# A change to a kernel

A Trainium2 kernel in raw Bass. Each change is traced through the code before it is run; then its result is given, and at the end why.

## The inputs

From the reference program:

~~~python
kernel_name = 'mk_hybrid_d2_jaxref_r8_0ae144'
~~~

The reference program's inputs, by name, type and shape:

~~~text
L0_attn_a_hidden_states: float32 [8, 256, 256]
L0_attn_a_Wq: float32 [2048, 256]
L0_attn_a_Wk: float32 [2048, 256]
L0_attn_a_Wv: float32 [2048, 256]
L0_attn_a_Wg: float32 [2048, 256]
L0_attn_a_Wo: float32 [256, 2048]
L0_attn_a_Ws1: float32 [16, 256]
L0_attn_a_Ws2: float32 [1024, 16]
L0_attn_a_bs2: float32 [1024]
L0_attn_a_g_norm_weight: float32 [128]
L0_attn_b_norm_w: float32 [256]
L0_attn_b_in_proj_w: float32 [3072, 256]
L0_attn_b_in_proj_b: float32 [3072]
L0_attn_b_conv_w: float32 [1536, 1, 4]
L0_attn_b_conv_b: float32 [1536]
L0_attn_b_x_proj_w: float32 [3096, 1536]
L0_attn_b_x_proj_b: float32 [3096]
L0_attn_b_A_log: float32 [24]
L0_attn_b_log2_alpha_base: float32 [24]
L0_attn_b_log2_beta: float32 [24]
L0_attn_b_surprise_ema: float32 [24]
L0_attn_b_out_proj_w: float32 [256, 1536]
L0_attn_b_out_proj_b: float32 [256]
L0_attn_b_res_gate: float32 [1]
L0_ffn_w_gate_up: float32 [2048, 256]
L0_ffn_w_proj: float32 [256, 1024]
L1_attn_a_qkv: float32 [256, 768]
L1_attn_a_o_proj: float32 [256, 256]
L1_attn_a_gamma: float32 [256]
L1_attn_a_beta: float32 [256]
L1_attn_b_w_q: float32 [256, 2048]
L1_attn_b_w_kv: float32 [256, 1024]
L1_attn_b_w_dense: float32 [2048, 256]
L1_ffn_gate_w: float32 [64, 256]
L1_ffn_w1: float32 [64, 176, 256]
L1_ffn_w2: float32 [64, 256, 176]
L1_ffn_w3: float32 [64, 176, 256]
L1_ffn_sw1: float32 [352, 256]
L1_ffn_sw2: float32 [256, 352]
L1_ffn_sw3: float32 [352, 256]
~~~

## The kernel

This version passes the check below. Parts that the changes do not touch are left out, as marked.

~~~python
from contextlib import ExitStack
import concourse.bass as bass
from concourse import mybir
F32 = mybir.dt.float32
BF16 = mybir.dt.bfloat16
F32R = mybir.dt.float32r
U32 = mybir.dt.uint32
I32 = mybir.dt.int32
ALU = mybir.AluOpType
ACT = mybir.ActivationFunctionType
AX = mybir.AxisListType
P = 128
BATCH, SEQ, D = 8, 256, 256
TILES = BATCH * SEQ // P
KD = D // P
TPB = SEQ // P
EPS_LN = 1e-5
EPS_F32 = 1.1920929e-07
def ds(i, n):
# ... lines 20 to 26 stand in the diff
        return self.n
    def wait(self, n):
        self.engine.wait_ge(self.sem, self.base + n)
# ... lines 30 to 49 stand in the diff
    def __init__(self, nc, layer):
        self.nc, self.layer, self.stack, self.sems = nc, layer, ExitStack(), []
    def __enter__(self):
        return self
    def __exit__(self, *e):
# ... lines 55 to 69 left out
class Shared:
    def __init__(self, s):
        self.x = s.sb("x", [P, TILES, D])
        self.xT = s.sb("xT", [P, KD, TILES * P])
# ... lines 74 to 76 left out
        self.minus_half = s.sb("minus_half", [P, TILES])
        self.ssm_norm_w, self.gamma, self.beta = (s.sb(n, [P, KD]) for n in ("ssm_norm_w", "gamma", "beta"))
def setup_block(nc, g, a, x_in, load=None):
    with Scope(nc, "setup") as s:
        loaded, made, own = s.sem("x_loaded"), s.sem("constants_made"), s.sem("pool_steps")
        with nc.Block() as block:
            @block.sync
            def _(sp):
                for h in range(4):
                    t = slice(h * TILES // 4, (h + 1) * TILES // 4)
# ... lines 87 to 94 left out
            def _(pool):
# ... lines 96 to 99 left out
                nc.gpsimd.affine_select(out=g.ident[:], in_=g.ident[:], compare_op=ALU.not_equal, fill=1.0,
                                        base=0, pattern=[[-1, P]], channel_multiplier=1).then_inc(made, 1)
                nc.gpsimd.affine_select(out=g.upper[:], in_=g.ones[:], compare_op=ALU.is_ge, fill=0.0,
                                        base=0, pattern=[[1, P]], channel_multiplier=-1).then_inc(made, 1)
                pool.wait_ge(made, 2)
def norm_block(nc, g, layer, second=None, scale=None, bias=None, residual=False, keep=None, load=None, make=None):
    with Scope(nc, f"{layer}_norm") as s:
        stats = s.sb("stats", [P, TILES, 6])
        work = s.sb("work", [P, 8, TILES])
# ... lines 109 to 124 left out
        with nc.Block() as block:
            @block.sync
            def _(sp):
                if load:
                    load(sp)
# ... lines 130 to 140 stand in the diff
                st.done(nc.vector.tensor_tensor(tmp2, stats[:, :, 2], stats[:, :, 5], ALU.add))
                st.mark(nc.vector.tensor_scalar(mean, mean, 0.5, None, ALU.mult))
                st.done(nc.vector.tensor_tensor(tmp, tmp, tmp, ALU.mult))
                st.done(nc.vector.scalar_tensor_tensor(out=tmp, in0=tmp, scalar=D / 4.0, in1=tmp2,
                                                       op0=ALU.mult, op1=ALU.add))
# ... lines 146 to 152 stand in the diff
                        if pool_works:
                            dve.wait_ge(added[i], r)
                        first = nc.vector.tensor_scalar(xn[i][:], g.x[:, ds(t, 1), :].rearrange("p a c -> p (a c)"),
                                                        mean[:, ds(t, 1)], rstd[:, ds(t, 1)],
                                                        ALU.subtract, ALU.mult)
                        if second is None:
                            first.then_inc(xn_ready[i], 1)
                        else:
                            first.then_inc(xn_half[i], 1)
# ... lines 162 to 167 stand in the diff
                    make(pool)
                pool.wait_ge(var_ready, 1)
                nc.gpsimd.tensor_tensor(rstd, ve, g.minus_half[:], ALU.pow).then_inc(rstd_ready, 1)
                if second is not None:
                    st = Steps(pool, pool_steps)
                    pool.wait_ge(rstd_ready, 1)
                    st.done(nc.gpsimd.tensor_tensor(ratio, rstd, rstd, ALU.mult))
                    st.done(nc.gpsimd.tensor_tensor(ratio, ratio, tmp, ALU.mult))
# ... lines 176 to 182 stand in the diff
                            if residual:
                                xt = g.x[:, ds(t, 1), :].rearrange("p a c -> p (a c)")
                                nc.gpsimd.tensor_tensor(xt, xt, xn[i][:], ALU.add).then_inc(added[i], 1)
# ... lines 186 to 201 stand in the diff
                    act.wait_ge(turned[i], r + 1)
                    if scale is None:
                        nc.scalar.activation(g.xT[:, :, ds((r * 2 + i) * P, P)], ps[i][:], ACT.Copy).then_inc(stored[i], KD)
                        return
                    for k in range(KD):
# ... lines 207 to 211 left out
                with act.Fori(1, TILES // 2) as r:
                    for i in range(2):
                        keep(r, i)
                for i in range(2):
                    act.wait_ge(stored[i], KD * TILES // 2)
def wait(engine, sem, value):
    if not (isinstance(value, int) and value <= 0):
        engine.wait_ge(sem, value)
# ... lines 220 to 228 left out
def attn_a_layer(nc, g, a):
    with Scope(nc, "attn_a") as s:
# ... lines 231 to 234 left out
        s1 = s.sb("s1", [17, TILES * P])
# ... lines 236 to 293 left out
def attn_a_block(nc, g, a, s, w, wo, ws2, s1, cos, sin, mask, smask):
# ... lines 295 to 332 left out
    oss_scaled = sems("oss_scaled")
    eps_o, eps_set = s.sb("eps_o", [P, TPB]), s.sem("eps_set")
    y_out, y_added, x_copied, x_half = (s.sem(n) for n in ("y_out", "y_added", "x_copied", "x_half"))
    dve_steps, act_steps = s.sem("dve_steps"), s.sem("act_steps")
    rounds = BATCH * PAIRS
# ... lines 338 to 350 stand in the diff
        step(rounds, 0, True, False, False)
    def head(n, u):
        return (n // BATCH) * 2 + u
    assert PAIR_W == BATCH * DA
    with nc.Block() as block:
        @block.sync
        def _(sp):
            def round_(n, p, tail, back, front):
                m, q = n + 1, 1 - p
                if front:
                    wait(sp, w_low, m - 1)
                    sp.dma_start(stage[q][:], a["w_qkvg"][:, ds(((m // BATCH + 1) % PAIRS) * PAIR_W + (m % BATCH) * DA, DA)]
                                 .rearrange("(k p) n -> p k n", p=P)).then_inc(w_staged[q], 16)
            run(sp, round_)
        @block.tensor
        def _(pe):
            mm, tr = nc.tensor.matmul, nc.tensor.transpose
            def round_(n, p, tail, back, front):
# ... lines 369 to 422 left out
                def turn_qv(u):
# ... lines 424 to 426 left out
                    elif tail:
# ... lines 428 to 651 left out
        def _(pool):
# ... lines 653 to 666 left out
            def round_(n, p, tail, back, front):
                m, q = n + 1, 1 - p
                def add_halves(u, t):
                    pool.wait_ge(roped[t][u], m + 1)
                    nc.gpsimd.tensor_tensor(m1[t][u][:], m1[t][u][:], m2[t][u][:], ALU.add).then_inc(added[t][u], 1)
                def rstd(u):
                    pool.wait_ge(oss_ready[u], n + 1)
                    nc.gpsimd.tensor_tensor(oss[u][:], oss[u][:], eps_o[:], ALU.add).then_inc(oss_scaled[u], 1)
                    pool.wait_ge(oss_scaled[u], n + 1)
                    nc.gpsimd.tensor_tensor(orstd[u][:], oss[u][:], g.minus_half[:, 0:TPB], ALU.pow).then_inc(rstd_ready[u], 1)
                if front and not (isinstance(n, int) and n + 2 >= rounds):
                    for u in two:
                        wait(pool, proj_out[1][u], m)
                    copy_x(n + 2, p)
                if front:
                    for t in range(TPB):
                        wait(pool, proj_out[t][1], m)
                    split_w(m, q)
                if front:
                    add_halves(0, 0)
                    add_halves(0, 1)
                    add_halves(1, 0)
                if back:
                    rstd(0)
                    rstd(1)
                if front:
                    add_halves(1, 1)
# ... lines 694 to 698 left out
GROUP = 64
def ternary_block(nc, g, layer, w_in, groups, rows, wT):
    width = w_in.shape[1]
    W = rows * width
    per = W // GROUP
    KW = width // P
    two = range(2)
    with Scope(nc, layer) as s:
        w32, wb, pos, sign, hat = ([s.sb(f"{n}{i}", [P, W], dt) for i in two] for n, dt in (
            ("w32_", F32), ("wb", BF16), ("magnitude", F32), ("sign", F32), ("hat", F32)))
        mag, scl32, thr = ([s.sb(f"{n}{i}", [P, per]) for i in two] for n in ("mag", "scl32_", "thr"))
        scl = [s.sb(f"scl{i}", [P, per], BF16) for i in two]
# ... lines 711 to 718 left out
        def spread(t):
            return t[:].unsqueeze(2).to_broadcast([P, per, GROUP])
# ... lines 721 to 791 left out
def ternary_ffn_block(nc, g, layer, guT, wpT, reloaded=None):
# ... lines 793 to 795 left out
    rounds = TOKENS // NT
    two = range(2)
    with Scope(nc, layer) as s:
# ... lines 799 to 812 left out
        with nc.Block() as block:
# ... lines 814 to 856 left out
                def round_(n, p, back, front):
                    m, q = n + 1, 1 - p
                    if not front:
                        return
                    for j in range(CH + 1):
                        if j < CH:
                            act.wait_ge(gateup_ready, m * CH + j + 1)
                            wait(act, h_ready, m * CH + j - 1)
                            nc.scalar.activation(th[j % 2][:], gate[j % 2][:], ACT.Tanh, scale=0.5).then_inc(tanh_ready, 1)
                        if j >= 1:
                            act.wait_ge(h_ready, m * CH + j)
                            if j == 1:
                                wait(act, y_ready, (m - 1) * NU)
                            nc.scalar.activation(hh[q][:, j - 1, :], h[(j - 1) % 2][:], ACT.Copy).then_inc(high_ready, 1)
                            wait(act, summed, m * (CH - 1) + (max(j - 3, 1) if j >= 3 else 0))
                            nc.scalar.activation(sq[(j - 1) % 2][:], h[(j - 1) % 2][:], ACT.Square).then_inc(squared, 1)
# ... lines 873 to 875 left out
                def round_(n, p, back, front):
                    m, q = n + 1, 1 - p
                    for j in range(CH):
                        if front and j:
                            pool.wait_ge(squared, m * CH + j + 1)
                            if j == 1:
                                wait(pool, ss_ready, m - 1)
                            else:
                                pool.wait_ge(summed, m * (CH - 1) + j - 1)
                            nc.gpsimd.tensor_tensor(acc[q][:], sq[0][:] if j == 1 else acc[q][:], sq[j % 2][:], ALU.add).then_inc(summed, 1)
                        if back and j == 3:
                            pool.wait_ge(ss_copied, n + 1)
                            for i in two:
                                wait(pool, y_added[i], n * 2)
                            nc.gpsimd.tensor_tensor(inv[:], ssum[:], g.minus_half[:, 0:NU], ALU.pow).then_inc(inv_ready, 1)
                pipelined(pool, rounds, round_)
            @block.vector
            def _(dve):
# ... lines 894 to 927 left out
                for i in two:
                    dve.wait_ge(y_added[i], TILES // 2)
# ... lines 930 to 949 left out
def conv_block(nc, g, a, s, xm, half):
# ... lines 951 to 969 left out
    dve_steps = s.sem("dve_steps")
    rounds = CM // 2
    with nc.Block() as block:
        @block.sync
        def _(sp):
# ... lines 975 to 987 stand in the diff
                        pe.wait_ge(ps_kept[i][t], r)
                        at = half * HT + t * NT
                        for k in range(KD):
# ... lines 991 to 1001 stand in the diff
                    for t in two:
                        act.wait_ge(ps_out[i][0] if t == 0 else mm_done[i], r + 1)
                        nc.scalar.activation(xp[i][:, 2 * t:2 * t + 2, PAD:], ps[i][t][:].rearrange("p (b n) -> p b n", b=2),
                                             ACT.Identity, bias=bias_now[i][:]).then_inc(ps_kept[i][t], 1)
                for i in two:
# ... lines 1007 to 1012 stand in the diff
                nc.gpsimd.memset(xp[i][:, :, 0:PAD], 0.0).then_inc(padded, 1)
            pool.wait_ge(small, 48)
            def copy_bias(r, i):
                wait(pool, conv_done[i], r)
                nc.gpsimd.tensor_copy(bias_now[i][:], bias[:, ds(r * 2 + i, 1)]).then_inc(bias_copied[i], 1)
            def split(r, i):
                high, low = (part[:, ds(r * 2 + i, 1), :].rearrange("p a c -> p (a c)") for part in xm)
                x = xg[i][:].rearrange("p b n -> p (b n)")
                pool.wait_ge(gated[i], r + 1)
                nc.gpsimd.tensor_copy(high, x).then_inc(high_done[i], 1)
                pool.wait_ge(high_done[i], r + 1)
                carry(nc, g, carriers[i], r)
# ... lines 1025 to 1035 stand in the diff
                pool.wait_ge(low_done[i], rounds)
        @block.vector
        def _(dve):
            st = Steps(dve, dve_steps)
            V = nc.vector
# ... lines 1041 to 1054 left out
                        st.done(ins)
                    else:
                        ins.then_inc(conv_done[i], 1)
            def gate(r, i):
                dve.wait_ge(th_done[i], r + 1)
# ... lines 1060 to 1072 stand in the diff
    M2 = 2 * HM
    NT = 512
    w = s.sb("w", [P, CM, M2])
    b = s.sb("b", [M2, 1])
    hv = s.sb("head_values", [P, 4, HM])
# ... lines 1078 to 1161 left out
def scan_block(nc, g, a, s, xm, surprise, ab, half):
# ... lines 1163 to 1208 left out
    rounds = CM * HB
    def run(engine, step, per_round=None, steps=None):
        for n in range(-1, HB - 1):
            step(n, n % 2, n >= 1, n >= 0, True, n == HB - 2)
        with engine.Fori(1, CM) as c:
            if steps:
                steps.enter(c - 1, HB * per_round)
# ... lines 1216 to 1223 left out
    with nc.Block() as block:
        @block.sync
        def _(sp):
# ... lines 1227 to 1245 left out
            with sp.Fori(2, CM + 1) as c:
# ... lines 1247 to 1251 left out
        def _(pool):
# ... lines 1253 to 1262 left out
            def split_low(pair, k):
                pool.wait_ge(w_high[k], pair + 1)
                G.tensor_tensor(group(ws[1], k), group(wx, k), group(ws[0], k), ALU.subtract).then_inc(w_low[k], 1)
            def round_(n, p, tail, back, front, split):
# ... lines 1267 to 1287 left out
                if front and not (isinstance(n, int) and n + 2 >= rounds):
# ... lines 1289 to 1298 left out
        def _(pe):
            mm, tr = nc.tensor.matmul, nc.tensor.transpose
            pe.wait_ge(loaded, 5 * 16)
            def round_(n, p, tail, back, front, split):
                m, q = n + 1, 1 - p
                def project_bc(k):
# ... lines 1305 to 1314 left out
                    elif k % GS == GS - 1:
# ... lines 1316 to 1406 left out
        def _(act):
# ... lines 1408 to 1410 left out
            def split_high(pair, k, used, count):
                act.wait_ge(wx_loaded[k], (pair + 1) * 16)
# ... lines 1413 to 1416 left out
            def round_(n, p, tail, back, front, split):
                m, q = n + 1, 1 - p
                if tail:
                    act.wait_ge(yzT_out, n)
                    F(yzT[:], pY[:, 0:SEQ], ACT.Copy).then_inc(yzT_kept, 1)
                if back:
                    act.wait_ge(g_ready, n + 1)
                    F(q2[:], q1[:], ACT.Tanh).then_inc(gt_ready, 1)
                if split:
                    split_high(m // HB + 1, 0, wx_used[0], m + 1)
                if front:
                    act.wait_ge(z_kept, m + 1)
                    F(zth[:], zt[:], ACT.Tanh, scale=0.5).then_inc(z_tanh, 1)
                if split:
                    split_high(m // HB + 1, 1, wx_used[1], m + 1)
                if front:
                    act.wait_ge(bc_out, m + 1)
                    act.wait_ge(bias_copied, m + 1)
                    bias = [bias_now[q][:, h:h + 1] for h in range(2)]
                    st.mark(F(BC[q][:, 0, :], pBC[q][:, 0, :], ACT.Identity, bias=bias[0]))
                    F(BC[q][:, 1, :], pBC[q][:, 1, :], ACT.Identity, bias=bias[1]).then_inc(bc_kept, 1)
                    st.mark(F(sq[q][:, 0, :], pBC[q][:, 0, :], ACT.Square, bias=bias[0]))
                    F(sq[q][:, 1, :], pBC[q][:, 1, :], ACT.Square, bias=bias[1]).then_inc(bc_squared, 1)
                    act.wait_ge(xt_out, m + 1)
                    F(xt[q][:], pG[:], ACT.Copy).then_inc(xt_kept, 1)
                if split:
                    split_high(m // HB + 1, 2, bc_out, m + 1)
# ... lines 1444 to 1509 left out
def small_attn_layer(nc, g, a):
    with Scope(nc, "small") as s:
# ... lines 1512 to 1518 left out
        def make(pool):
            nc.gpsimd.memset(neg[:], 0.0).then_inc(made, 1)
            pool.wait_ge(made, 1)
            nc.gpsimd.affine_select(out=neg[:], in_=neg[:], compare_op=ALU.is_ge, fill=-1e30,
                                    base=0, pattern=[[-1, P]], channel_multiplier=1).then_inc(made, 1)
        norm_block(nc, g, "small", second=EPS_LN, scale=g.gamma, bias=g.beta, residual=True, load=load, make=make)
        small_attn_block(nc, g, s, wqkv, wo, neg, loaded, made)
def small_attn_block(nc, g, s, wqkv, wo, neg, loaded, made):
    two = range(2)
    def per(name, shape):
        return [s.sb(f"{name}{u}", shape) for u in two]
    xc = per("xc", [P, KD, SEQ])
    qkT = per("qkT", [P, 4, SEQ])
    v = per("v", [P, TPB, D])
    sm = per("sm", [P, 3, P])
    pr = per("pr", [P, 3, P])
    pT = per("pT", [P, 3, P])
    cT = per("cT", [P, KD, SEQ])
    nmax, esum, rs = (per(n, [P, TPB]) for n in ("nmax", "esum", "rs"))
# ... lines 1538 to 1544 left out
     pr_ready, pT_out, pT_kept, c_out, c_kept, y_out, y_added) = (sems(n) for n in (
         "x_copied", "q_out", "q_kept", "k_out", "k_kept", "v_out", "v_kept", "s_out", "s_masked", "max_ready",
         "exp_ready", "pr_ready", "pT_out", "pT_kept", "c_out", "c_kept", "y_out", "y_added"))
    dve_steps, act_steps = s.sem("dve_steps"), s.sem("act_steps")
    rounds = BATCH // 2
# ... lines 1550 to 1564 stand in the diff
                        for e in range(2):
                            for k in range(KD):
                                c = (2 * half + e) * P
                                last = mm(QK[u][:, e, :], wqkv[:, k, c:c + P], g.xT[:, k, ds((r * 2 + u) * SEQ, SEQ)],
                                          start=(k == 0), stop=(k == KD - 1))
# ... lines 1570 to 1599 left out
                    last.then_inc(c_out[u], 1)
                for u in two:
                    pe.wait_ge(c_kept[u], r + 1)
                    for t in range(TPB):
                        for e in range(2):
# ... lines 1605 to 1615 stand in the diff
                    F(qkT[u][:, 0:2, :], QK[u][:], ACT.Copy, scale=D ** -0.5).then_inc(q_kept[u], 1)
                    act.wait_ge(k_out[u], r + 1)
                    F(qkT[u][:, 2:4, :], QK[u][:], ACT.Copy).then_inc(k_kept[u], 1)
                    act.wait_ge(v_out[u], r + 1)
                    act.wait_ge(c_out[u], r)
# ... lines 1621 to 1625 left out
                      accum_out=esum[u][:, 1:2]).then_inc(exp_ready[u], 1)
                for u in two:
                    act.wait_ge(pT_out[u], r + 1)
                    F(pT[u][:], M[u][:], ACT.Copy).then_inc(pT_kept[u], 1)
                for u in two:
# ... lines 1631 to 1642 stand in the diff
                    st.mark(V.tensor_tensor(sm[u][:, 0, :], M[u][:, 0, :], neg[:], ALU.add))
                    st.mark(V.tensor_scalar(sm[u][:, 1, :], M[u][:, 1, :], 0.0, None, ALU.add))
                    st.done(V.tensor_tensor(sm[u][:, 2, :], M[u][:, 2, :], neg[:], ALU.add))
                    st.mark(V.tensor_reduce(nmax[u][:, 0:1], sm[u][:, 0, :], AX.X, ALU.max, negate=True))
                    V.tensor_reduce(nmax[u][:, 1:2], sm[u][:, 1:3, :], AX.XY, ALU.max, negate=True).then_inc(max_ready[u], 1)
                for u in two:
                    dve.wait_ge(exp_ready[u], r + 1)
                    st.done(V.reciprocal(rs[u][:], esum[u][:]))
                    st.mark(V.tensor_scalar(pr[u][:, 0, :], pr[u][:, 0, :], rs[u][:, 0:1], None, ALU.mult))
                    V.tensor_scalar(pr[u][:, 1:3, :], pr[u][:, 1:3, :], rs[u][:, 1:2], None, ALU.mult).then_inc(pr_ready[u], 1)
                for u in two:
                    dve.wait_ge(y_out[u], r + 1)
# ... lines 1655 to 1660 stand in the diff
HS = 2 * HE
TOKENS = BATCH * SEQ
SKIP = 65536.0
SUMS = 2
def moe_layer(nc, g, a, layer, dram):
    xn_rows, buf, x_rows = dram
    with Scope(nc, layer) as s:
# ... lines 1668 to 1670 left out
        with Scope(nc, f"{layer}_first") as f:
            xn = f.sb("xn", [P, TILES, D])
# ... lines 1673 to 1693 left out
def route_block(nc, g, a, layer, xn, xn_rows, x_rows, buf, weights):
    U = TILES // 2
    HU = U // 2
    two = range(2)
    with Scope(nc, layer) as s:
# ... lines 1699 to 1714 left out
        before = s.sb("before", [P, U + 1, NE])
# ... lines 1716 to 1727 left out
        with nc.Block() as block:
            @block.sync
            def _(sp):
# ... lines 1731 to 1735 left out
                for rows in x_rows[1:]:
                    sp.dma_start(rows.rearrange("(t p) d -> p t d", p=P), zrow[:].unsqueeze(1).to_broadcast([P, TILES + 1, D])).then_inc(stored, 16)
# ... lines 1738 to 1745 left out
            def _(pool):
# ... lines 1747 to 1753 left out
                G.affine_select(out=strict[:], in_=g.ones[:], compare_op=ALU.is_gt, fill=0.0, base=0,
                                pattern=[[1, P]], channel_multiplier=-1).then_inc(tables, 1)
                G.iota(iota_e[:], pattern=[[0, U], [1, NE]], base=0, channel_multiplier=0,
                       allow_small_or_imprecise_dtypes=True).then_inc(tables, 1)
                G.iota(tok[:], pattern=[[P, U]], base=0, channel_multiplier=1,
                       allow_small_or_imprecise_dtypes=True).then_inc(tables, 1)
                G.iota(empty[:, :, 0:1], pattern=[[1, CAP], [1, 1]], base=TOKENS, channel_multiplier=0,
# ... lines 1761 to 1769 left out
                pool.wait_ge(scattered, 16 * TILES * TOPK)
            @block.tensor
            def _(pe):
# ... lines 1773 to 1775 left out
                for r in two:
# ... lines 1777 to 1783 left out
                        wait(pe, lt_kept, n)
                        for u in range(HU):
                            last = nc.tensor.transpose(Lt[:, u, :], lT[:, u * P:(u + 1) * P], g.ident[:])
                        last.then_inc(lt_out, 1)
                    pe.wait_ge(mask_ready, r + 1)
# ... lines 1789 to 1797 stand in the diff
                for r in two:
                    for h in two:
                        n = r * 2 + h
                        act.wait_ge(logits_out, n + 1)
                        wait(act, lt_out, n)
                        nc.scalar.activation(lT[0:NE, :], L[:], ACT.Copy).then_inc(logits_kept, 1)
                        act.wait_ge(lt_out, n + 1)
                        wait(act, exp_asked, r)
# ... lines 1806 to 1813 stand in the diff
                V = nc.vector
                dve.wait_ge(tables, 4)
                for r in two:
                    dve.wait_ge(lt_kept, 2 * r + 2)
                    st.done(V.tensor_reduce(nm[:], lg[:], AX.X, ALU.max))
# ... lines 1819 to 1865 left out
                                                   op0=ALU.mult, op1=ALU.add))
                    st.wait(st.n)
                    st.done(V.scalar_tensor_tensor(out=ssl[:], in0=keepf[:], scalar=-SKIP, in1=gsl[:],
                                                   op0=ALU.mult, op1=ALU.add))
                    st.done(V.tensor_scalar(ssl[:], ssl[:], SKIP, None, ALU.add))
# ... lines 1871 to 1879 stand in the diff
        rows = s.sb("rows", [NE, CAP, 2])
        ps = s.ps("ps", [P, 2, NE])
        loaded, turned, kept = s.sem("loaded"), s.sem("turned"), s.sem("kept")
        with nc.Block() as block:
            @block.sync
# ... lines 1885 to 1898 left out
def shared_expert(nc, g, a, layer, s):
# ... lines 1900 to 1916 left out
    def gate_up(pe, c):
        pe.wait_ge(loaded, 64)
        for j, (at, size) in enumerate(parts):
            i = j % 2
            pe.wait_ge(h_ready, c * CH + (j - 1 if j >= 2 else 0))
            for bank, first in ((gate[i], at), (up[i], HS + at)):
                for k in range(KD):
                    last = nc.tensor.matmul(bank[0:size, :], w13[:, k, first:first + size], g.xT[:, k, ds(c * NT, NT)],
# ... lines 1925 to 1957 left out
def experts_block(nc, g, a, layer, xn_rows, idx, gate, x_rows, weights):
    U = EU
    rounds = NE // U
    two, four = range(2), range(U)
    HB = HE - P
    with Scope(nc, layer) as s:
# ... lines 1964 to 1979 left out
        W = [s.ps(f"W{u}", [P, 2, P]) for u in two]
        Yp = [s.ps(f"Y{u}", [P, D]) for u in two]
        def per(name, n=U):
            return [s.sem(f"{name}{u}") for u in range(n)]
        gathered = [per(f"gathered{p}_") for p in two]
        x_out, x_kept, h_out, th_ready, hh_ready, w_out, w_kept, y_out, y_kept, stored = (
            per(n) for n in ("x_out", "x_kept", "h_out", "th_ready", "hh_ready",
                             "w_out", "w_kept", "y_out", "y_kept", "stored"))
        dve_steps, act_steps = s.sem("dve_steps"), s.sem("act_steps")
# ... lines 1989 to 2001 stand in the diff
            return count * (U // 2) + u // 2
        with nc.Block() as block:
            @block.sync
            def _(sp):
# ... lines 2006 to 2012 stand in the diff
                            sp.wait_ge(y_out[u], n + 1)
                            weights.load2(n + 2, p, u)
                run(sp, round_)
                for u in four:
                    sp.wait_ge(stored[u], 16 * rounds)
            @block.gpsimd
            def _(pool):
# ... lines 2020 to 2040 left out
                            out=x_rows[u % SUMS], out_offset=bass.IndirectOffsetOnAxis(ap=to[:, u:u + 1], axis=0),
                            in_=out[u][:], in_offset=None, compute_op=ALU.add).then_inc(stored[u], 16)
                def round_(n, p, back, front):
                    if not back:
                        gather(0, 0)
# ... lines 2046 to 2052 stand in the diff
            @block.tensor
            def _(pe):
                mm, tr = nc.tensor.matmul, nc.tensor.transpose
                def round_(n, p, back, front):
                    m, q = n + 1, 1 - p
# ... lines 2058 to 2100 left out
                def round_(n, p, back, front):
                    m, q = n + 1, 1 - p
                    for u in four:
                        b = u % 2
                        if front:
                            act.wait_ge(x_out[u], m + 1)
                            if u >= 2:
                                act.wait_ge(h_out[u - 2], m + 1)
                            else:
                                wait(act, h_out[u + 2], m)
                            F(xeT[b][:], X[b][:], ACT.Copy).then_inc(x_kept[u], 1)
                        if back:
                            act.wait_ge(w_out[u], n + 1)
                            if u >= 2:
                                act.wait_ge(y_out[u - 2], n + 1)
                            else:
                                wait(act, y_out[u + 2], n)
                            st.mark(F(hTa[b][:], W[b][:, 0, :], ACT.Copy))
                            F(hTb[b][:], W[b][0:HB, 1, :], ACT.Copy).then_inc(w_kept[u], 1)
                        if front:
                            act.wait_ge(h_out[u], m + 1)
                            if u >= 2:
                                act.wait_ge(hh_ready[u - 2], m + 1)
                            else:
                                wait(act, hh_ready[u + 2], m)
                            F(th[b][:], H[b][:, 0:HE], ACT.Tanh, scale=0.5).then_inc(th_ready[u], 1)
# ... lines 2127 to 2131 left out
                def round_(n, p, back, front):
                    m, q = n + 1, 1 - p
                    for u in four:
                        b = u % 2
                        if back:
                            dve.wait_ge(y_out[u], n + 1)
                            wait(dve, stored[u], n * 16)
                            V.tensor_scalar(out[u][:], Yp[b][:], gate[:, ds(n * U + u, 1)], None, ALU.mult).then_inc(y_kept[u], 1)
                        if front:
                            dve.wait_ge(th_ready[u], m + 1)
                            st.done(V.scalar_tensor_tensor(out=sg[b][:], in0=th[b][:], scalar=1.0, in1=H[b][:, 0:HE],
                                                           op0=ALU.add, op1=ALU.mult))
                            wait(dve, w_out[u], m - 1)
                            V.tensor_tensor(hh[q][u][:], sg[b][:], H[b][:, HE:2 * HE], ALU.mult).then_inc(hh_ready[u], 1)
                run(dve, round_, U, st)
def sum_block(nc, g, layer, x_rows):
    QT = TILES // 4
    with Scope(nc, layer) as s:
        part = [s.sb(f"part{i}", [P, TILES, D]) for i in range(SUMS - 1)]
# ... lines 2151 to 2169 left out
def gqa_layer(nc, g, a):
    with Scope(nc, "gqa") as s:
# ... lines 2172 to 2185 left out
        def make(pool):
            nc.gpsimd.memset(neg[:], 0.0).then_inc(made, 1)
            pool.wait_ge(made, 1)
            nc.gpsimd.affine_select(out=neg[:], in_=neg[:], compare_op=ALU.is_ge, fill=-1e30,
                                    base=0, pattern=[[-1, P]], channel_multiplier=1).then_inc(made, 1)
# ... lines 2191 to 2193 left out
def gqa_block(nc, g, s, wq, wkv, wd, neg, idb, loaded, made):
# ... lines 2195 to 2217 left out
        "s_out", "max_ready", "exp_ready", "pn_ready", "pT_out", "pT_kept", "c_out", "c_kept"))
    q_out, q_kept, qT_out, qT_kept = ([s.sem(f"{n}{t}") for t in range(TPB)] for n in ("q_out", "q_kept", "qT_out", "qT_kept"))
    kv_out, kv_kept, kT_out, kT_kept, y_out, y_added, x_copied = (s.sem(n) for n in (
        "kv_out", "kv_kept", "kT_out", "kT_kept", "y_out", "y_added", "x_copied"))
    dve_steps, act_steps = s.sem("dve_steps"), s.sem("act_steps")
# ... lines 2223 to 2235 stand in the diff
        @block.tensor
        def _(pe):
            mm, tr = nc.tensor.matmul, nc.tensor.transpose
            pe.wait_ge(loaded, 7 * 16)
            pe.wait_ge(made, 3)
# ... lines 2241 to 2394 left out
        def _(dve):
# ... lines 2396 to 2401 left out
            def round_(n, p, back, front):
                if not back:
                    return
                def row_max(h):
                    dve.wait_ge(s_out[h], n + 1)
                    st.mark(V.tensor_reduce(nmax[h][:, 0:1], M[h][:, 0, :], AX.X, ALU.max, negate=True))
                    V.tensor_reduce(nmax[h][:, 1:2], M[h][:, 1:3, :], AX.XY, ALU.max, negate=True).then_inc(max_ready[h], 1)
                def normalise(h):
                    dve.wait_ge(exp_ready[h], n + 1)
                    st.done(V.reciprocal(rs[h][:], esum[h][:]))
                    st.mark(V.tensor_scalar(pn[h][:, 0, :], pr[h][:, 0, :], rs[h][:, 0:1], None, ALU.mult))
                    V.tensor_scalar(pn[h][:, 1:3, :], pr[h][:, 1:3, :], rs[h][:, 1:2], None, ALU.mult).then_inc(pn_ready[h], 1)
                def keep_pT(h):
                    dve.wait_ge(pT_out[h], n + 1)
                    V.tensor_copy(pT[h][:], M[h][:]).then_inc(pT_kept[h], 1)
                for h in heads:
                    row_max(h)
                for pair in ((0, 1), (2, 3)):
                    for h in pair:
                        normalise(h)
                    for h in pair:
                        keep_pT(h)
                dve.wait_ge(y_out, n + 1)
                xt = g.x[:, ds((n // NG) * TPB, TPB), :]
                V.tensor_tensor(xt, xt, Y[:], ALU.add).then_inc(y_added, 1)
# ... lines 2427 to 2429 left out
        def _(pool):
# ... lines 2431 to 2436 left out
            def round_(n, p, back, front):
                m = n + 1
                if front and not (isinstance(n, int) and n + 2 >= rounds):
                    wait(pool, q_out[1], m)
                    wait(pool, kv_out, m)
                    copy_x(n + 2, p)
# ... lines 2443 to 2559 left out
~~~

## The check

Each version is built for the chip and then run in the instruction-level simulator with its race detector on. The run must end, and the outputs must be finite and agree with the reference within bounds. A version can fail by a data race, a semaphore race, a deadlock, NaN or inf, wrong values, a read of memory that it has not written, or a refusal by the build. The simulator fills memory that was never written with NaN and refuses most reads of bytes that still belong to an earlier tile.

## Change 1, to the kernel above

~~~diff
--- before.py
+++ after.py
@@ -20,7 +20,7 @@
     return bass.ds(i, n)
 class Steps:
     def __init__(self, engine, sem):
-        self.engine, self.sem, self.base, self.n = engine, sem, 0, 0
+        self.engine, self.sem, self.base, self.n, self.first = engine, sem, 0, 0, 0
     def mark(self, instruction):
         instruction.then_inc(self.sem, 1)
         self.n += 1
@@ -30,20 +30,30 @@
     def done(self, instruction):
         self.wait(self.mark(instruction))
     def enter(self, i, per_round):
-        self.saved, self.per = self.base + self.n, per_round
-        self.base, self.n = i * per_round + self.saved, 0
+        self.base, self.n, self.per = self.base + self.n, 0, per_round
+        self.peeled = isinstance(i, int)
+        if not self.peeled:
+            self.saved = self.base - self.first * per_round
+            self.base = i * per_round + self.saved
     def leave(self, rounds):
         assert self.n == self.per, (self.n, self.per)
-        self.base, self.n = self.saved + rounds * self.per, 0
+        if self.peeled:
+            self.first = 1 if rounds > 1 else 0
+        else:
+            self.base, self.n, self.first = self.saved + rounds * self.per, 0, 0
 def pipelined(engine, rounds, step, per_round=None, steps=None):
     step(-1, 1, False, True)
-    with engine.Fori(0, (rounds - 2) // 2) as i:
+    def pair(i):
         if steps:
             steps.enter(i, 2 * per_round)
         for p in range(2):
             step(i * 2 + p, p, True, True)
         if steps:
             steps.leave((rounds - 2) // 2)
+    pair(0)
+    if (rounds - 2) // 2 > 1:
+        with engine.Fori(1, (rounds - 2) // 2) as i:
+            pair(i)
     step(rounds - 2, 0, True, True)
     step(rounds - 1, 1, True, False)
 class Scope:
@@ -130,11 +140,14 @@
             @block.vector
             def _(dve):
                 st = Steps(dve, dve_steps)
-                with dve.Fori(0, TILES) as t:
+                def round_(t):
                     st.enter(t, 1)
                     st.mark(nc.vector.bn_stats(stats[:, ds(t, 1), :].rearrange("p a c -> p (a c)"),
                                                g.x[:, ds(t, 1), :].rearrange("p a c -> p (a c)")))
                     st.leave(TILES)
+                round_(0)
+                with dve.Fori(1, TILES) as t:
+                    round_(t)
                 st.wait(0)
                 st.mark(nc.vector.tensor_tensor(mean, stats[:, :, 1], stats[:, :, 4], ALU.add))
                 st.mark(nc.vector.tensor_tensor(tmp, stats[:, :, 1], stats[:, :, 4], ALU.subtract))
@@ -146,7 +159,7 @@
                 st.done(nc.vector.tensor_scalar(ve, tmp, 1.0 / D, EPS_LN, ALU.mult, ALU.add))
                 nc.vector.tensor_scalar(tmp, tmp, 1.0 / D, None, ALU.mult).then_inc(var_ready, 1)
                 dve.wait_ge(rstd_ready, 2 if second is not None else 1)
-                with dve.Fori(0, TILES // 2) as r:
+                def round_(r):
                     for i in range(2):
                         t = r * 2 + i
                         dve.wait_ge(turned[i], r)
@@ -162,6 +175,9 @@
                             dve.wait_ge(xn_half[i], r + 1)
                             nc.vector.tensor_scalar(xr[i][:], xn[i][:], rstd2[:, ds(t, 1)], None,
                                                     ALU.mult).then_inc(xn_ready[i], 1)
+                round_(0)
+                with dve.Fori(1, TILES // 2) as r:
+                    round_(r)
             @block.gpsimd
             def _(pool):
                 if make:
@@ -176,7 +192,7 @@
                     st.done(nc.gpsimd.tensor_scalar(ratio, ratio, second, None, ALU.add))
                     nc.gpsimd.tensor_tensor(rstd2, ratio, g.minus_half[:], ALU.pow).then_inc(rstd_ready, 1)
                 if pool_works:
-                    with pool.Fori(0, TILES // 2) as r:
+                    def round_(r):
                         for i in range(2):
                             t = r * 2 + i
                             pool.wait_ge(xn_ready[i], r + 1)
@@ -186,16 +202,22 @@
                             else:
                                 nc.gpsimd.tensor_copy(keep[:, ds(t, 1), :].rearrange("p a c -> p (a c)"),
                                                       xn[i][:]).then_inc(added[i], 1)
+                    round_(0)
+                    with pool.Fori(1, TILES // 2) as r:
+                        round_(r)
                     for i in range(2):
                         pool.wait_ge(added[i], TILES // 2)
             @block.tensor
             def _(pe):
-                with pe.Fori(0, TILES // 2) as r:
+                def round_(r):
                     for i in range(2):
                         pe.wait_ge(xn_ready[i], r + 1)
                         pe.wait_ge(stored[i], r * KD)
                         nc.tensor.transpose(ps[i][:, 0, :], src[i][:, 0:P], g.ident[:])
                         nc.tensor.transpose(ps[i][:, 1, :], src[i][:, P:D], g.ident[:]).then_inc(turned[i], 1)
+                round_(0)
+                with pe.Fori(1, TILES // 2) as r:
+                    round_(r)
             @block.scalar
             def _(act):
                 def keep(r, i):
@@ -338,13 +360,17 @@
     def run(engine, step, per_round=None, steps=None):
         step(-1, 1, False, False, True)
         step(0, 0, False, True, True)
-        with engine.Fori(0, (rounds - 4) // 2) as i:
+        def pair(i):
             if steps:
                 steps.enter(i, 2 * per_round)
             for n in (1, 2):
                 step(i * 2 + n, n % 2, True, True, True)
             if steps:
                 steps.leave((rounds - 4) // 2)
+        pair(0)
+        if (rounds - 4) // 2 > 1:
+            with engine.Fori(1, (rounds - 4) // 2) as i:
+                pair(i)
         step(rounds - 3, 1, True, True, True)
         step(rounds - 2, 0, True, True, True)
         step(rounds - 1, 1, True, True, False)
@@ -975,13 +1001,16 @@
             sp.dma_start(bias[:], a["in_bxT"]).then_inc(small, 16)
             sp.dma_start(cw[:], a["conv_wT"].rearrange("(c p) n -> p c n", p=P)).then_inc(small, 16)
             sp.dma_start(cb[:], a["conv_bT"]).then_inc(small, 16)
-            with sp.Fori(0, rounds) as r:
+            def round_(r):
                 for i in two:
                     sp.wait_ge(mm_done[i], r)
                     sp.dma_start(w[i][:], a["in_wx"][ds(r * 2 + i, 1), :, :, :].rearrange("a p k n -> p (a k) n")).then_inc(w_loaded[i], 16)
+            round_(0)
+            with sp.Fori(1, rounds) as r:
+                round_(r)
         @block.tensor
         def _(pe):
-            with pe.Fori(0, rounds) as r:
+            def round_(r):
                 for i in two:
                     pe.wait_ge(w_loaded[i], (r + 1) * 16)
                     for t in two:
@@ -991,11 +1020,14 @@
                             last = nc.tensor.matmul(ps[i][t][:], w[i][:, k, :], g.xT[:, k, at:at + NT],
                                                     start=(k == 0), stop=(k == KD - 1))
                         last.then_inc(ps_out[i][0] if t == 0 else mm_done[i], 1)
+            round_(0)
+            with pe.Fori(1, rounds) as r:
+                round_(r)
         @block.scalar
         def _(act):
             act.wait_ge(small, 48)
             act.wait_ge(padded, 2)
-            with act.Fori(0, rounds) as r:
+            def round_(r):
                 for i in two:
                     act.wait_ge(conv_done[i], r)
                     act.wait_ge(bias_copied[i], r + 1)
@@ -1007,6 +1039,9 @@
                     act.wait_ge(conv_done[i], r + 1)
                     act.wait_ge(gated[i], r)
                     nc.scalar.activation(th[i][:], acc[i][:], ACT.Tanh).then_inc(th_done[i], 1)
+            round_(0)
+            with act.Fori(1, rounds) as r:
+                round_(r)
         @block.gpsimd
         def _(pool):
             for i in two:
@@ -1025,11 +1060,15 @@
                 nc.gpsimd.tensor_tensor(low, x, high, ALU.subtract).then_inc(low_done[i], 1)
             for i in two:
                 copy_bias(0, i)
-            with pool.Fori(0, rounds - 1) as r:
+            def round_(r):
                 for i in two:
                     copy_bias(r + 1, i)
                 for i in two:
                     split(r, i)
+            round_(0)
+            if rounds - 1 > 1:
+                with pool.Fori(1, rounds - 1) as r:
+                    round_(r)
             for i in two:
                 split(rounds - 1, i)
             for i in two:
@@ -1060,13 +1099,16 @@
                 dve.wait_ge(low_done[i], r)
                 V.scalar_tensor_tensor(out=xg[i][:], in0=th[i][:], scalar=1.0, in1=acc[i][:],
                                        op0=ALU.add, op1=ALU.mult).then_inc(gated[i], 1)
-            with dve.Fori(0, rounds) as r:
+            def round_(r):
                 st.enter(r, 2 * 3)
                 conv(r, 0)
                 conv(r, 1)
                 gate(r, 0)
                 gate(r, 1)
                 st.leave(rounds)
+            round_(0)
+            with dve.Fori(1, rounds) as r:
+                round_(r)
             for i in two:
                 dve.wait_ge(gated[i], rounds)
 def surprise_block(nc, g, a, s, xm, surprise, ab):
@@ -1550,15 +1592,18 @@
     with nc.Block() as block:
         @block.gpsimd
         def _(pool):
-            with pool.Fori(0, rounds) as r:
+            def round_(r):
                 for u in two:
                     pool.wait_ge(v_out[u], r)
                     nc.gpsimd.tensor_copy(xc[u][:], g.xT[:, :, ds((r * 2 + u) * SEQ, SEQ)]).then_inc(x_copied[u], 1)
+            round_(0)
+            with pool.Fori(1, rounds) as r:
+                round_(r)
         @block.tensor
         def _(pe):
             mm = nc.tensor.matmul
             pe.wait_ge(loaded, 32)
-            with pe.Fori(0, rounds) as r:
+            def round_(r):
                 for u in two:
                     for half, (out, kept) in enumerate(((q_out, q_kept), (k_out, k_kept))):
                         pe.wait_ge(k_kept[u] if half == 0 else q_kept[u], r + half)
@@ -1605,11 +1650,14 @@
                             last = mm(V_[u][:, t, :], cT[u][:, e, t * P:(t + 1) * P], wo[:, e, :],
                                       start=(e == 0), stop=(e == 1))
                     last.then_inc(y_out[u], 1)
+            round_(0)
+            with pe.Fori(1, rounds) as r:
+                round_(r)
         @block.scalar
         def _(act):
             st = Steps(act, act_steps)
             F = nc.scalar.activation
-            with act.Fori(0, rounds) as r:
+            def round_(r):
                 st.enter(r, 2)
                 for u in two:
                     act.wait_ge(q_out[u], r + 1)
@@ -1631,12 +1679,15 @@
                     act.wait_ge(c_out[u], r + 1)
                     F(cT[u][:], C[u][:], ACT.Copy).then_inc(c_kept[u], 1)
                 st.leave(rounds)
+            round_(0)
+            with act.Fori(1, rounds) as r:
+                round_(r)
         @block.vector
         def _(dve):
             st = Steps(dve, dve_steps)
             V = nc.vector
             dve.wait_ge(made, 2)
-            with dve.Fori(0, rounds) as r:
+            def round_(r):
                 st.enter(r, 2 * 4 + 2 * 2)
                 for u in two:
                     dve.wait_ge(s_out[u], r + 1)
@@ -1655,6 +1706,9 @@
                     xt = g.x[:, ds((r * 2 + u) * TPB, TPB), :]
                     V.tensor_tensor(xt, xt, V_[u][:], ALU.add).then_inc(y_added[u], 1)
                 st.leave(rounds)
+            round_(0)
+            with dve.Fori(1, rounds) as r:
+                round_(r)
             for u in two:
                 dve.wait_ge(y_added[u], rounds)
 NE, TOPK, CAP, HE = 64, 6, 128, 176
@@ -1789,9 +1843,12 @@
                     wait(pe, pos_read, r)
                     mm(Pp[:], g.ones[:], before[:, 0:U, :], start=True, stop=False)
                     mm(Pp[:], strict[:], mask[:], start=False, stop=True).then_inc(pos_out, 1)
-                with pe.Fori(0, TILES // 4) as c:
+                def round_(c):
                     shared.gate_up(pe, c)
                     shared.project(pe, c)
+                round_(0)
+                with pe.Fori(1, TILES // 4) as c:
+                    round_(c)
             @block.scalar
             def _(act):
                 act.wait_ge(tables, 4)
@@ -1806,8 +1863,11 @@
                         nc.scalar.activation(lg[:, h * HU:(h + 1) * HU, :], Lt[:, :, 0:NE], ACT.Copy).then_inc(lt_kept, 1)
                     act.wait_ge(exp_asked, r + 1)
                     nc.scalar.activation(e[:], e[:], ACT.Exp).then_inc(exp_ready, 1)
-                with act.Fori(0, TILES // 4) as c:
+                def round_(c):
                     shared.tanh(act, c)
+                round_(0)
+                with act.Fori(1, TILES // 4) as c:
+                    round_(c)
             @block.vector
             def _(dve):
                 st = Steps(dve, dve_steps)
@@ -1871,9 +1931,12 @@
                     st.done(V.tensor_copy(sslots[r][:], ssl[:]))
                     V.tensor_scalar(tok[:], tok[:], float(U * P), None, ALU.add).then_inc(slots_ready, 1)
                     dve.wait_ge(slots_ready, r + 1)
-                with dve.Fori(0, TILES // 4) as c:
+                def round_(c):
                     shared.hidden(dve, c)
                     shared.add(dve, c)
+                round_(0)
+                with dve.Fori(1, TILES // 4) as c:
+                    round_(c)
                 dve.wait_ge(shared.y_added, TILES)
 def slots_block(nc, g, layer, buf, idx, gate):
     with Scope(nc, layer) as s:
@@ -1989,13 +2052,17 @@
         x_moved, to_ready, cur_ready = (s.sem(n) for n in ("x_moved", "to_ready", "cur_ready"))
         def run(engine, step, per_round=None, steps=None):
             step(-1, 1, False, True)
-            with engine.Fori(0, (rounds - 2) // 2) as i:
+            def pair(i):
                 if steps:
                     steps.enter(i, 2 * per_round)
                 for p in two:
                     step(i * 2 + p, p, True, True)
                 if steps:
                     steps.leave((rounds - 2) // 2)
+            pair(0)
+            if (rounds - 2) // 2 > 1:
+                with engine.Fori(1, (rounds - 2) // 2) as i:
+                    pair(i)
             step(rounds - 2, 0, True, True)
             step(rounds - 1, 1, True, False)
         def before(count, u):
@@ -2006,7 +2073,7 @@
                 def round_(n, p, back, front):
                     if not back:
                         sp.dma_start(x_rows[0][0:TOKENS, :].rearrange("(t p) d -> p t d", p=P), g.x[:]).then_inc(x_moved, 16)
-                    elif not isinstance(n, int):
+                    elif not (isinstance(n, int) and n >= rounds - 2):
                         for u in four:
                             sp.wait_ge(h_out[u], n + 1)
                             weights.load13(n + 2, p, u)
@@ -2046,7 +2113,7 @@
                         gather(1, 1)
                         pool.wait_ge(x_moved, 16)
                         return
-                    if not isinstance(n, int):
+                    if not (isinstance(n, int) and n >= rounds - 2):
                         gather(n + 2, p)
                     add(n)
                 run(pool, round_)
@@ -2223,13 +2290,17 @@
     rounds = BATCH * NG
     def run(engine, step, per_round=None, steps=None):
         step(-1, 1, False, True)
-        with engine.Fori(0, (rounds - 2) // 2) as i:
+        def pair(i):
             if steps:
                 steps.enter(i, 2 * per_round)
             for p in two:
                 step(i * 2 + p, p, True, True)
             if steps:
                 steps.leave((rounds - 2) // 2)
+        pair(0)
+        if (rounds - 2) // 2 > 1:
+            with engine.Fori(1, (rounds - 2) // 2) as i:
+                pair(i)
         step(rounds - 2, 0, True, True)
         step(rounds - 1, 1, True, False)
     with nc.Block() as block:
~~~

### Trace

1. Hunks in the diff's order.
- `Steps`: a new attribute `first`; `enter` and `leave` gain a branch for a Python integer index (`peeled`). This touches the step semaphore thresholds wherever `enter` and `leave` are called.
- `pipelined`: the loop body becomes `pair(i)`, called with 0, then `Fori(1, (rounds-2)//2)` if that is more than one.
- `norm_block`: the stats loop (`stats`, `dve_steps`), vector round (`xn`, `turned`, `xn_half`), pool round (`added`) and PE round (`ps`, `stored`) are peeled.
- attn `run`: `pair(0)`, then a loop from 1.
- `conv_block`: sp, pe, act, pool and dve loops are peeled (`w`, `w_loaded`, `mm_done`, `ps_out`, `conv_done`, `gated`, `bias_now`).
- `small_attn_block`: pool, pe, act and dve loops are peeled.
- `route_block`: the three shared-expert loops over `c` are peeled.
- `experts_block`: `run` is peeled, and two tests on `isinstance(n, int)` change.
- `gqa_block`: `run` is peeled.
No buffer, bank or semaphore is added, so no space sum is needed.

2. `Steps` with numbers. Take base B, n = k, per = 6, rounds = 4. `enter(0, 6)` sets base = B+k, n = 0, `peeled` true. The body's marks wait for B+k+1 to B+k+6. `leave(4)` passes the assertion (6 == 6) and sets `first = 1`, leaving n = 6. Then `enter(r, 6)` with a register: base = B+k+6, n = 0; `saved` = B+k+6 - 1*6 = B+k; base = r*6 + B+k. At r = 1 the first mark waits for B+k+7, the next unused value. At r = 3 the last is B+k+24. `leave(4)` sets base = B+k+24, n = 0, first = 0. The old code gave the same values on every trip. Closed by `self.saved = self.base - self.first * per_round`.

3. Does a block with one trip keep the count? With rounds = 1, `leave(1)` sets `first = 0`, base stays B+k and n stays 6. The next mark gives B+k+7, which is right. After a peeled `leave`, n is folded into base by the next `enter`, and `done` waits for base + n, so leaving n at 6 is harmless for the marks that follow.

4. Does a caller pass an index that is neither 0 nor the peeled register? `scan_block` calls `steps.enter(c - 1, HB * per_round)` inside `Fori(1, CM)`. `c - 1` is a register expression, so `peeled` is false; `first` is 0 from the constructor, so saved = base and base = (c-1)*per + saved. This matches the old formula. At c = 1 the offset is 0.

5. Stats loop of `norm_block`. `round_(0)` marks the first `bn_stats`; the loop covers t = 1 to 15. `leave(TILES)` is called with 16 both times, giving base = 0 + 16. `st.wait(0)` then waits for 16, all tiles. A wait for fewer would let `mean` read unwritten `stats`; 16 increments are made (1 + 15), so the wait is both exact and reachable.

6. Norm rounds. TILES//2 = 8, so trips are 0 and 1 to 7. In trip 0 the vector engine waits `turned[i] >= 0` and the PE waits `stored[i] >= 0`; both hold at once. `pool_works` gives `added[i] >= 0`. Trip 1: `turned[i] >= 1`, `added[i] >= 1`, `stored[i] >= KD = 2`. Each of these comes from trip 0: transpose `.then_inc(turned[i], 1)`, the pool operation, and the activation `.then_inc(stored[i], KD)`. Trip 7 waits 7, 7 and 14. The tail `added[i] >= 8` gets 1 + 7. The increments sit on the same instructions as before, so no release moves earlier. The local `first` in the vector round is a plain variable in the closure and does not touch `Steps.first`.

7. Does a literal wait of zero matter? Bass accepts a static `wait_ge(dma_sem, i*32)` with i = 0 in its memcpy kernel, and a counter at zero meets it.

8. `pipelined`: can `pair(0)` run where the old loop's range was empty? That needs rounds = 2, since `pair(0)` is unguarded. In `ternary_ffn_block`, rounds = TOKENS // NT = 2048 // NT. The wait `wait(pool, y_added[i], n * 2)` and the tail `TILES // 2` = 8 give 2 per round for each i, hence 4 rounds. (4-2)//2 = 1: the old loop ran n = 0, 1; now `pair(0)` runs n = 0, 1 and the guard `1 > 1` emits no loop. Then n = 2, 3 follow. The order is identical. Whether `ternary_block` calls `pipelined`, and with what count, is in left-out lines.

9. Integer rounds inside `ternary_ffn_block`. At n = 0, m = 1: `wait(act, h_ready, m*CH + j - 1)` is positive, and `wait(act, y_ready, (m-1)*NU)` is 0 and skipped. At n = 1 it waits for NU. Skipping an integer wait of 0 drops no ordering.

10. attn `run`. Old trips: i = 0 gives n = 1, 2; the last i = (rounds-4)//2 - 1 gives n = rounds-5 and rounds-4. Now `pair(0)` gives n = 1 (p = 1) and 2 (p = 0), and the loop starts at n = 3. With rounds = BATCH*PAIRS, a multiple of 8, the sequence reaches rounds-4, then rounds-3 follows. The sp address with m = 2 is `((2 // 8 + 1) % PAIRS) * PAIR_W + 2*DA`, plain arithmetic. The pool test `not (isinstance(n, int) and n + 2 >= rounds)` at n = 1 and 2 is 3 >= rounds and 4 >= rounds, both false for rounds >= 8, so `copy_x` stays. Lines 369 to 651 are partly left out.

11. Conv. The sp trip 0 waits `mm_done[i] >= 0`; trip 1 waits for 1 before reloading `w[i]`, and `mm_done` comes from the last matmul on t = 1. PE matmuls complete in order by the Trainium skill's TensorEngine page, so the t = 0 matmuls reading `w[i]` are finished too. PE waits `w_loaded[i] >= 16`, then 32; each buffer has its own semaphore. Scalar trip 0 needs `bias_copied[i] >= 1`, given by `copy_bias(0, i)` before the pool's round.

12. Conv pool: `round_(0)` copies bias 1 after `wait(pool, conv_done[i], 1)`, since `copy_bias(r + 1, i)` passes r = 1, then runs `split(0, i)`. Is a cycle possible? `conv(0)` needs scalar round 0, which needs `bias_copied >= 1`, already given. It closes. The loop covers 1 to rounds-2 under its guard, and `split(rounds - 1, i)` remains. The vector body marks 2*3 steps; a wrong count would trip the assertion in the build, and the old loop had the same assertion on the same body. `gated[i]` ends at rounds.

13. Small attention, rounds = 4. Pool trip 0 waits `v_out[u] >= 0`, trip 3 waits 3. PE trip 0, half 0 waits `k_kept[u] >= 0`; half 1 waits `q_kept[u] >= 1`, incremented by the scalar copy after `q_out`. Vector marks: per u, 3 on `sm` plus 1 on `nmax`, then 1 reciprocal and 1 scale, so 8 + 4 = 12 = `2 * 4 + 2 * 2`. Tail `y_added[u] >= 4` gets 1 + 3. `last` is assigned inside the closure before its use in the printed lines.

14. Shared expert, TILES//4 = 4. `gate_up(pe, 0)` waits `h_ready >= 0` at j = 0, and `c * CH + j - 1` only for j >= 2, never negative. `tanh`, `hidden` and `add` are left out. The trips stay 0 to 3 and `shared.y_added` keeps its total.

15. Experts, rounds = 16, 7 pairs. The old test `not isinstance(n, int)` would have skipped weights and gathers for n = 0, 1, starving rounds 2 and 3. The new test is `n >= rounds - 2` = 14: n = 0 and 1 load rounds 2 and 3; loop n = 2 to 13 loads 4 to 15; n = 14, 15 load nothing. In pool, `back` false returns earlier, so n = -1 never reaches it. In sp, n = 0 waits `h_out[u] >= 1` before `load13(2, 0, u)` overwrites slot 0, and `y_out[u] >= 1` before `load2`. These are the old register values. `add(n)` still follows `gather`, and `stored[u]` still totals 16*16.

16. Gqa: rounds = BATCH*NG, at least 8; `pair(0)` gives n = 0, 1. `copy_x(n + 2, p)` is kept because n + 2 >= rounds is false. The address `(n // NG) * TPB` is integer arithmetic.

17. Weighing. Every printed loop executes the same dynamic instruction stream, with the first trip static. The riskiest point is the reload of experts' weight slots and gathered rows at n = 0 and 1, closed by `elif not (isinstance(n, int) and n >= rounds - 2)` and its pool twin. The step counter is closed by `self.base - self.first * per_round`. What remains is a type test or a two-round `pipelined` call in the left-out lines. The forecast is a pass.

Verdict before the run: it passes the check (chance of passing: 91 in 100).

### Result

The version passed the check.

## Why change 1 passed

A near version deadlocked:

~~~text
DeadlockException: Deadlock detected!
simulate(): machine quiescent with 14 timeline(s) still parked — deadlock:
  Core 0: DVE waits for an instruction of its own.
  The program has branches, so an instruction said to be still to come may never run.
  Core 0: DVE is stuck at I-131 (TensorTensor, kernel.py:142): attn_a_norm_dve_steps (Sem102) is 16 and must be >= 32. DVE I-131 (TensorTensor, kernel.py:142) would add 1, but DVE is stuck at it; 6 more instructions would add to it.
  Core 0: PE is stuck at I-202 (
~~~

From that version to this one (the hunks that bear on the fault; 10 others are left out):

~~~diff
--- before.py
+++ after.py
@@ -21,5 +21,5 @@
 class Steps:
     def __init__(self, engine, sem):
-        self.engine, self.sem, self.base, self.n = engine, sem, 0, 0
+        self.engine, self.sem, self.base, self.n, self.first = engine, sem, 0, 0, 0
     def mark(self, instruction):
         instruction.then_inc(self.sem, 1)
@@ -31,12 +31,18 @@
         self.wait(self.mark(instruction))
     def enter(self, i, per_round):
-        self.saved, self.per = self.base + self.n, per_round
-        self.base, self.n = i * per_round + self.saved, 0
+        self.base, self.n, self.per = self.base + self.n, 0, per_round
+        self.peeled = isinstance(i, int)
+        if not self.peeled:
+            self.saved = self.base - self.first * per_round
+            self.base = i * per_round + self.saved
     def leave(self, rounds):
         assert self.n == self.per, (self.n, self.per)
-        self.base, self.n = self.saved + rounds * self.per, 0
+        if self.peeled:
+            self.first = 1 if rounds > 1 else 0
+        else:
+            self.base, self.n, self.first = self.saved + rounds * self.per, 0, 0
 def pipelined(engine, rounds, step, per_round=None, steps=None):
     step(-1, 1, False, True)
-    with engine.Fori(0, (rounds - 2) // 2) as i:
+    def pair(i):
         if steps:
             steps.enter(i, 2 * per_round)
~~~

The fragile place is the count in `Steps`. A peeled trip calls `enter` and `leave` for the same logical loop that the `Fori` then enters again. The old `leave` added `rounds * self.per` on every call.

With the old `leave`, the norm's stats loop goes wrong. `round_(0)` calls `st.leave(TILES)` and sets base to 16. The loop's `enter(t, 1)` then takes 16 as `saved`, and its `leave` sets base to 32. Only 1 + 15 = 16 `bn_stats` increments exist, so `st.wait(0)` asks for 32.

The near version's message says exactly this: `attn_a_norm_dve_steps` "is 16 and must be >= 32", with DVE stuck at a TensorTensor, the kind of instruction that follows `st.wait(0)`. That version has the peeled norm loop with the old `enter` and `leave`.

Here the peeled `leave` only sets `self.first = 1 if rounds > 1 else 0`. The loop's `enter` uses `self.saved = self.base - self.first * per_round`. After trip 0, base + n is 1, so saved is 1 - 1 = 0. At t = 1 the base is 1, and after the last trip `leave` gives 0 + 16 = 16, which the 16 increments meet.

The rule, that a threshold must not exceed the increments that will be made, comes from the code and the message.

On a chip. No chip run of this version is shown, and a pass in the simulator leaves that open.

The trace in hindsight. The forecast was right. Steps 2 and 5 decided it: the offset formula and the wait for 16 against 1 + 15 increments, the very count the near version missed. Step 8 says an empty range in the old loop "needs rounds = 2"; rounds = 3 also gives (3 - 2) // 2 = 0. This changes nothing, because the block it tests has 4 rounds.

Step 15's "rounds = 16" rests on `EU`, which is not printed; the name `four = range(U)` suggests 4. Steps 8, 10 and 14 noted left-out lines. The result settles, for this checker, the doubt about left-out type tests and about `pipelined` callers with too few rounds.

To carry over. When a first trip is peeled out of a counted loop, recompute the step counter's base after the peeled trip and after the loop, and compare the next wait with the increments actually made. Also check `isinstance(n, int)` tests that used to tell the loop's trips from the edge rounds.
